# A change to a kernel

A Trainium2 kernel in raw Bass for eight cores. Each change is traced through the code before it is run; then its result is given, and at the end why.

## The inputs

The reference program's inputs, by name, type and shape, before any split over the cores:

~~~text
L0_attn_x: float32 [4, 1024, 128]
L0_attn_ln_w: float32 [128]
L0_attn_ln_b: float32 [128]
L0_attn_W_in: float32 [128, 512]
L0_attn_conv_w: float32 [256, 1, 4]
L0_attn_conv_b: float32 [256]
L0_attn_W_xproj: float32 [256, 136]
L0_attn_W_dt: float32 [8, 256]
L0_attn_b_dt: float32 [256]
L0_attn_A_log: float32 [256, 64]
L0_attn_D: float32 [256]
L0_attn_W_out: float32 [256, 128]
L0_ffn_wqkv: float32 [2, 128, 1536]
L0_ffn_q_scale: float32 [2, 64]
L0_ffn_k_scale: float32 [2, 64]
L0_ffn_wo: float32 [2, 512, 128]
L0_ffn_ln_g: float32 [2, 128]
L0_ffn_ln_b: float32 [2, 128]
L0_ffn_w1: float32 [2, 128, 682]
L0_ffn_b1: float32 [2, 682]
L0_ffn_w2: float32 [2, 341, 128]
L0_ffn_b2: float32 [2, 128]
L0_c: float32 [4, 128]
L0_wmod: float32 [128, 768]
~~~

## The kernel

This version passes the check below. Parts that the changes do not touch are left out, as marked.

~~~python
from contextlib import ExitStack
import numpy as np
import concourse.bass as bass
from concourse import mybir
F32 = mybir.dt.float32
BF16 = mybir.dt.bfloat16
ALU = mybir.AluOpType
ACT = mybir.ActivationFunctionType
AX = mybir.AxisListType.X
P = 128
BATCHES = 4
CORES = 8
# ... lines 13 to 15 left out
NC2 = L // BANK
# ... lines 17 to 22 left out
GRP = 32
NG = 2 * NS // GRP
LAYERS = 2
HEADS = 8
DH = 64
WIN = 64
PAIRS = HEADS // 2
INNER = HEADS * DH
HID = int(D * 4 * 2 / 3)
FB = 3
FROWS = [min(P, HID - P * f) for f in range(FB)]
OWN = 9 * WIN
REACH = LAYERS * (WIN + 2)
HALO = 4
LIVE = OWN + HALO
WARM = L - LIVE
OFF = L - OWN
LW = LIVE // NC2
KEPT = L - OWN
assert OWN - REACH + HALO >= KEPT and LIVE % NC2 == 0
AW = OWN + WIN
CW = AW // NC2
A0 = L - AW
NWIN = OWN // WIN
# ... lines 47 to 52 stand in the diff
TILES = BANK // P
T_BLOCKS = 4
T_PAIRS = T_BLOCKS // 2
# ... lines 56 to 72 left out
LN2 = float(np.log(2.0))
NORM_SHIFT = 20
# ... lines 75 to 82 left out
    def wait(self, k=None):
        self.eng.wait_ge(self.sem, self.k if k is None else k)
FFN_IN_ATTN = {7: [("wo", 0, 0)], 8: [("dev", 0, 0)], 9: [("var", 0, 0)], 11: [("norm", 0, 0)]}
FFN_BETWEEN = [[("ag", 0, 0), ("wo", 1, 0), ("ag", 0, 1), ("ag", 0, 2), ("dev", 1, 0), ("w2", 0, 0), ("var", 1, 0)],
# ... lines 87 to 96 stand in the diff
W2_BANKS = (3, 5)
def row_banks(ch, f, last):
    return (0, 1) if f == 1 and (ch == 0 or last) else (6, 7)
VECS = {"ln_w": 1, "ln_b": 1, "c": 1, "flag": 1, "conv_b": HALVES, "D": HALVES, "qk": 4 * LAYERS,
        "ln_g": LAYERS, "ln_b2": LAYERS, "b2": LAYERS, "b1": 2 * FB * LAYERS}
def adaln_block(nc, x, vecs, W_in, conv_w, W_xproj, W_dt, A_log, W_out, wqkv, wo, w1, w2, wmod,
                k_ident, k_centre, k_heads, k_spread, k_mask, k_tables, out):
    b_rows = nc.dram_tensor("b_rows", (NS, L), F32, kind="Internal").ap()
    c_rows = nc.dram_tensor("c_rows", (NS, UPRIGHT), F32, kind="Internal").ap()
    with ExitStack() as ctx:
        def sb(name, shape, dt=F32):
            return ctx.enter_context(nc.sbuf_tensor(name, shape, dt))
        def sem(name):
            return ctx.enter_context(nc.semaphore(name))
        ps = ctx.enter_context(nc.psum_tensor("ps", [P, 8, BANK], F32))
        def banks(first, n=NC2, rows=slice(0, P)):
            return ps[rows, first:first + n, :].rearrange("p a b -> p (a b)")
        ident = sb("ident", [P, P])
        ident16 = sb("ident16", [P, P], BF16)
        centre = sb("centre", [P, P])
        mean_col = sb("mean_col", [P, 1])
        ln_var = sb("ln_var", [P, NC2, CWIN])
        rstd = sb("rstd", [P, NC2, CWIN])
        minus_half = sb("minus_half", [P, 1])
        xT = sb("xT", [P, L])
        hres = sb("hres", [P, L])
        hf = sb("hf", [P, AW])
        lnA = sb("lnA", [P, L])
        lnB = sb("lnB", [P, L])
        fin = sb("fin", [P, AW])
        mod = sb("mod", [P, 6])
        gate = sb("gate", [P, 2])
        gtmp = sb("gtmp", [P, 2, 2])
        silu_c = sb("silu_c", [P, 1])
        vec_s = sb("vec_s", [P, sum(VECS.values())])
        at, col = {}, 0
        for name, width in VECS.items():
            at[name], col = vec_s[:, col:col + width], col + width
# ... lines 135 to 142 stand in the diff
        used = [0]
        def carve(n):
            a = arena[:, used[0]:used[0] + n]
            used[0] += n
            assert used[0] <= ARENA, used[0]
            return a
        def carve3(a, n):
            return carve(a * n).rearrange("p (a n) -> p a n", a=a)
        zs = carve3(HALVES, LIVE)
        zt = carve3(T_BLOCKS, DI)
        gated_t = carve3(T_BLOCKS, DI)
        up_C = [carve3(HALVES, UPRIGHT) for _ in range(2)]
        turned_C = [carve(2 * DI) for _ in range(TURNS)]
        xn = carve(L + TAPS - 1)
        w_in = carve(2 * DI)
        w_taps = carve3(TAPS, P)
        conv_cols = carve(TAPS)
        A = carve3(HALVES, NS)
        w_x = carve3(HALVES, RANK + 2 * NS)
# ... lines 162 to 193 left out
        first_weights = sb("first_weights", [P, 3 * INNER + 2 * INNER + PAIRS * D + 2 * HID + FB * D + 4 * AW])
# ... lines 195 to 198 left out
        weights = [layer_weights(take_first), layer_weights(carve)]
        w_qkv, w_rot, w_1 = ([w[k] for w in weights] for k in ("qkv", "rot", "1"))
        w_o = [w["o"].rearrange("p (a n) -> p a n", a=PAIRS) for w in weights]
        w_2 = [w["2"].rearrange("p (a n) -> p a n", a=FB) for w in weights]
        tables = [w["tables"].rearrange("p (a n) -> p a n", a=4) for w in weights]
        hs = carve(AW)
        fs = carve(AW)
        gbuf = carve3(FB, CW)
        abuf = carve3(FB, CW)
        qbd = carve(PAIRS * (NWIN + 1) * P).rearrange("p (a w n) -> p a w n", a=PAIRS, w=NWIN + 1)
        kT = carve3(PAIRS, AW)
        vtok = carve3(NWIN, INNER)
# ... lines 211 to 222 stand in the diff
        srec = carve3(2, PAIRS)
        fdev, fsq = lnB[:, 0:CW], lnB[:, BANK:BANK + CW]
        names = """consts_in mod_in mamba_in attn_in silu_c mod_ps mod_sb consts_ok prep_ok a_ok
            x_in ln_dev ln_sq ln_var_ps ln_eps ln_rstd ln_bc ln_kept hres_ok xn_ok xi_ps conv_ok xc_ps z_ps u_ok zs_ok
            dtr_ps dtr_ok bc_ps bc_ok b_out c_out c_in dt_ps sp_abs sp_y series_ok sp_ok du_ok up_free up_acc
# ... lines 228 to 234 stand in the diff
            vec_step act_step pool_step pool_series marks""".split()
        s = {n: sem(n) for n in names}
        b_in = [sem(f"b_in{k}") for k in range(ROWS_B)]
        norm_loads = [(centre[:], k_centre), (xT[:], x)]
        mod_loads = [(vec_s[:], vecs), (wmod_s, wmod), (ident[:], k_ident)]
# ... lines 240 to 261 left out
        def _(sp):
# ... lines 263 to 270 left out
            sp.dma_start(heads[:], k_heads).then_inc(s["consts_in"], 16)
# ... lines 272 to 290 left out
            for l in range(LAYERS):
                sp.wait_ge(s["v_ok"], ATILES * (l + 1) + 2)
                sp.dma_start(vtok[0:WIN, 1:NWIN:2, :], vtok[WIN:P, 0:NWIN - 1:2, :]).then_inc(s["v_moved"], 16)
                sp.dma_start(vtok[WIN:P, 1:NWIN:2, :], vtok[0:WIN, 2:NWIN:2, :]).then_inc(s["v_moved"], 16)
            for ch, (c0, c1) in enumerate(FCOLS):
                sp.wait_ge(s["end_ok"], ch + 1)
                sp.dma_start(out[:, c0 - WIN:c1 - WIN], xT[:, A0 + c0:A0 + c1]).then_inc(s["stored"], 16)
            sp.wait_ge(s["stored"], 16 * NC2)
        @block.tensor
        def _(pe):
# ... lines 301 to 305 left out
            def on_all_rows(bank, ch, width, tiles):
                for t in range(tiles):
                    mm = pe.matmul(ps[:, bank, t * width:(t + 1) * width],
                                   rstd[0:width, ch, t:t + 1].broadcast_to([width, P]), ident[0:width, 0:width],
# ... lines 310 to 321 left out
            def ln_roots(q):
                for ch in range(NC2):
                    pe.wait_ge(s["ln_rstd"], NC2 * q + ch + 1)
# ... lines 325 to 331 stand in the diff
            pe.wait_ge(s["silu_c"], 1)
            for j in range(6):
# ... lines 334 to 340 left out
            for ch in range(NC2):
                pe.wait_ge(s["xn_ok"], ch + 1)
                pe.matmul(ps[:, 2 + ch, :], w_in[:, P:DI], chunk(xn, ch, first=TAPS - 1), start=True, stop=True)\
                    .then_inc(s["xi_ps"], 1)
            for ch in range(NC2):
                for k in range(TAPS):
                    mm = pe.matmul(ps[:, ch, :], w_taps[:, k, :], chunk(xn, ch, first=k),
# ... lines 348 to 384 left out
            for b in range(T_BLOCKS):
                for m in range(HALVES):
                    mm = pe.matmul(ps[:, 5, b * NS:(b + 1) * NS], u[:, m, T0 + b * P:T0 + (b + 1) * P],
                                   w_x[:, m, RANK + NS:], start=(b == 0 and m == 0), stop=(m == HALVES - 1),
                                   skip_group_check=True)
# ... lines 390 to 414 left out
            def sum_pair(G, k):
                pe.wait_ge(s["ht_ok"], T_PAIRS * G + k + 1)
                pe.matmul(ps[:, k, :], ident[:], turned_C[(T_PAIRS * G + k) % TURNS], start=False, stop=False,
                          skip_group_check=True).then_inc(s["yt_acc"], 1)
            def sum_upright(G):
                pe.wait_ge(s["hc_ok"], G + 1)
                pe.wait_ge(s["dbu_ok"], min(G + 5, NS))
                pe.matmul(ps[:, UP_BANK, 0:HALVES * UPRIGHT], ident[:], up_C[G % 2].rearrange("p a n -> p (a n)"),
                          start=False, stop=False, skip_group_check=True).then_inc(s["y_up"], 1)
# ... lines 424 to 434 left out
            for k in range(T_PAIRS):
                pe.wait_ge(s["gated_t"], k + 1)
                for b in range(2):
                    for m in range(HALVES):
                        mm = pe.transpose(ps[:, 7 - 4 * k, m * DI + b * P:m * DI + (b + 1) * P],
                                          gated_t[:, 2 * k + b, m * P:(m + 1) * P], ident[:])
# ... lines 441 to 449 left out
            deviations(lambda ch: chunk(xT, ch, CW, A0), [(s["x1_ok"], ch + 1) for ch in range(NC2)])
            ln_variances(2)
            ln_roots(2)
# ... lines 453 to 459 stand in the diff
                pe.matmul(ps[:, st % 2, 0:c1 - c0], w_qkv[l][:, col:col + P], hs[:, c0:c1], start=True, stop=True)
                pe.matmul(ps[:, 2 + st % 2, 0:c1 - c0], w_rot[l][:, col:col + P], hs[:, c0:c1],
                          start=True, stop=True).then_inc(s["qk_ps"], 1)
            def values(l, t):
                n = ATILES * l + t
                pe.wait_ge(s["v_ok"], n + 1)
# ... lines 466 to 476 stand in the diff
                for w in range(max(ch * CWIN, 1), (ch + 1) * CWIN):
# ... lines 478 to 495 stand in the diff
                pe.wait_ge(s["exp_ok"], n + 1)
                if (w + 1) % CWIN in (0, 1):
                    pe.wait_ge(s["k_ok"], PAIRS * (NC2 * l + (w + 1) // CWIN + 1) + 1)
                pe.matmul(ps[:, n % 2, :], ident16[:], mask[:, min(w, 1), :], start=True, stop=False,
                          skip_group_check=True)
                for hp in range(PAIRS):
                    mm = pe.matmul(ps[:, n % 2, hp * P:(hp + 1) * P], qbd[:, hp, w + 1, :],
                                   kT[:, hp, w * WIN:(w + 2) * WIN], start=False, stop=True, skip_group_check=True)
                mm.then_inc(s["sim_ps"], 1)
            def turn(l, w):
# ... lines 506 to 508 left out
                for hp in range(PAIRS):
                    mm = pe.transpose(ps[:, 2 + n % 2, hp * P:(hp + 1) * P], pr[:, n % 2, hp * P:(hp + 1) * P], ident[:])
                mm.then_inc(s["pt_ps"], 1)
            def weigh(l, w):
# ... lines 513 to 522 left out
                mm.then_inc(s["o_ps"], 1)
            def ffn(l, what, ch, f):
                K = NC2 * l + ch
                c0, c1 = FCOLS[ch]
                width = c1 - c0
                if what == "wo":
                    pe.wait_ge(s["o_ok"], NWIN * l + c1 // WIN)
# ... lines 530 to 535 left out
                if what == "dev":
# ... lines 537 to 539 left out
                    pe.matmul(ps[:, 5, 0:width], centre[:], fs[:, c0:c1], start=True, stop=True).then_inc(s["f_dev"], 1)
                if what == "var":
                    pe.wait_ge(s["f_sq"], K + 1)
                    pe.wait_ge(s["f_kept"], K + 1)
                    variances(5, fsq, 0, WIN, width // WIN).then_inc(s["f_var"], 1)
                if what == "norm":
                    pe.wait_ge(s["f_rstd"], K + 1)
                    on_all_rows(5, ch, WIN, width // WIN).then_inc(s["f_bc"], 1)
                if what == "ag":
                    rows, o = FROWS[f], f * P
# ... lines 550 to 557 left out
                    pe.matmul(ps[0:rows, a_bank, 0:width], w_1[l][:, o:o + rows], fin[:, c0:c1], start=True, stop=True)
                    pe.matmul(ps[0:rows, g_bank, 0:width], w_1[l][:, HID + o:HID + o + rows], fin[:, c0:c1],
                              start=True, stop=True).then_inc(s["ag_ps"], 1)
                if what == "w2":
                    for k, rows in enumerate(FROWS):
                        pe.wait_ge(s["ff_ok"], FB * K + k + 1)
                        mm = pe.matmul(ps[:, W2_BANKS[ch], 0:width], w_2[l][0:rows, k, :], abuf[0:rows, k, 0:width],
                                       start=(k == 0), stop=(k == FB - 1))
                    mm.then_inc(s["w2_ps"], 1)
            pe.wait_ge(s["attn_in"], 32)
            pe.wait_ge(s["consts_in"], 16)
            pe.wait_ge(s["ident16_ok"], 1)
            for l in range(LAYERS):
                pe.wait_ge(weights_in[l], 16 * N_LOADS)
                pe.wait_ge(weights_ok[l], N_SCALED)
# ... lines 573 to 583 stand in the diff
                    for piece in FFN_IN_PROJ.get(st, ()):
                        if l:
                            ffn(l - 1, *piece)
                scores(l, 0)
                for g in range(NWIN + 3):
# ... lines 589 to 592 left out
                    for piece in FFN_IN_ATTN.get(g, ()):
# ... lines 594 to 598 left out
                    for j in LATE_INV_AT.get(g, ()):
                        inverse(l, PAIRS + j)
# ... lines 601 to 606 left out
        def _(act):
            own = Steps(act, s["act_step"])
            def ln_squares(q):
                width, tiles = LN_TILES[q]
                for ch in range(NC2):
                    act.wait_ge(s["ln_dev"], NC2 * q + ch + 1)
                    act.activation(lnB[:, ch * BANK:ch * BANK + width * tiles], ps[:, 4 + ch, 0:width * tiles],
                                   ACT.Square).then_inc(s["ln_sq"], 1)
            def ln_eps(q):
                width, tiles = LN_TILES[q]
                for ch in range(NC2):
                    act.wait_ge(s["ln_var_ps"], NC2 * q + ch + 1)
                    act.activation(ln_var[0:width, ch, 0:tiles], ps[0:width, 6 + ch, 0:tiles], ACT.Identity,
                                   bias=epsv[0:width, 0:1]).then_inc(s["ln_eps"], 1)
# ... lines 621 to 626 left out
            for m, src, ready in ((1, u[:, 1, :], (s["conv_ok"], 1)), (0, banks(0), (s["xc_ps"], NC2))):
                act.wait_ge(*ready)
                act.activation(u[:, m, :], src, ACT.Silu, bias=at["conv_b"][:, m:m + 1]).then_inc(s["u_ok"], 1)
# ... lines 630 to 634 left out
            def rows_copy(ch):
                act.wait_ge(s["bc_ps"], ch + 1)
                act.copy(bc[:, ch * BANK:(ch + 1) * BANK], ps[:, 4 + ch, :]).then_inc(s["bc_ok"], 1)
            for m in range(HALVES):
# ... lines 639 to 642 left out
                act.activation(spY[:, m, :], spY[:, m, :], ACT.Exp, scale=-1.0).then_inc(s["sp_y"], 1)
            act.wait_ge(s["sp_y"], HALVES)
            table(act, LOG)
            for m in range(HALVES):
                act.activation(spL[:, m, :], spY[:, m, :], ACT.Ln, bias=epsv[:, 1:2]).then_inc(s["sp_ok"], 1)
            act.wait_ge(s["z_ps"], 1)
            act.copy(zt.rearrange("p a n -> p (a n)"), banks(6)).then_inc(s["zs_ok"], 1)
# ... lines 650 to 653 left out
            act.copy(C_cols.rearrange("p a n -> p (a n)"), ps[:, 5, 0:T_BLOCKS * NS]).then_inc(s["ct_ok"], 1)
            def decays(G, m):
                if G:
                    act.wait_ge(s["h_ok"], HALVES * (G - 1) + m + 1)
                act.activation(decay(m), steps[:, m, :], ACT.Exp, scale=A[:, m, G:G + 1]).then_inc(s["da_ok"], 1)
            def turned_outputs(G, k):
# ... lines 660 to 664 left out
                for b in range(2):
                    o = act.activation(turned_C[n % TURNS][:, b * DI:(b + 1) * DI], bank[:, b * DI:(b + 1) * DI], ACT.Copy,
                                       scale=C_cols[:, 2 * k + b, G:G + 1])
# ... lines 668 to 690 left out
            act.copy(zs[:, :, UPRIGHT:UPRIGHT + 2 * P], ps[:, 7, :].rearrange("p (a n) -> p a n", a=HALVES))\
                .then_inc(s["gated"], 1)
            ln_squares(2)
            ln_eps(2)
# ... lines 695 to 728 stand in the diff
                act.wait_ge(s["prob_ok"], n + 1)
                for hp in range(PAIRS):
                    cols = slice(hp * P, (hp + 1) * P)
                    e = act.activation(ex[:, n % 2, cols], ps[:, n % 2, cols], ACT.Exp, bias=nmax[:, n % 2, hp:hp + 1],
                                       scale=qinv[:, w + 1, hp:hp + 1])
                e.then_inc(s["exp_ok"], 1)
            def turned(l, w):
                n = NWIN * l + w
                act.wait_ge(s["pt_ps"], n + 3)
                act.wait_ge(s["o_ps"], n + 1)
                act.copy(pT[:, n % 2, :], ps[:, 2 + n % 2, :]).then_inc(s["pt_ok"], 1)
            def ffn(l, what, ch, f):
                K = NC2 * l + ch
                width = FCOLS[ch][1] - FCOLS[ch][0]
                if what == "dev":
                    act.wait_ge(s["f_dev"], K + 1)
                    act.activation(fsq[:, 0:width], ps[:, 5, 0:width], ACT.Square).then_inc(s["f_sq"], 1)
                if what == "var":
                    act.wait_ge(s["f_var"], K + 1)
                    tiles = width // WIN
                    act.activation(ln_var[0:WIN, ch, 0:tiles], ps[0:WIN, 5, 0:tiles], ACT.Identity,
                                   bias=epsv[0:WIN, 0:1]).then_inc(s["f_eps"], 1)
                if what == "ag":
                    rows = FROWS[f]
# ... lines 753 to 755 left out
                    act.activation(gbuf[0:rows, f, 0:width], ps[0:rows, row_banks(ch, f, l == LAYERS - 1)[1], 0:width],
                                   ACT.Gelu, bias=b1s[0:rows, l, 1, f:f + 1]).then_inc(s["g_ok"], 1)
            def prepare_weights(l, part):
                if part == 0:
                    act.wait_ge(weights_in[l], 16 * N_LOADS)
                if part < 2:
                    act.copy(head_halves(w_rot[l])[:, :, part, :], head_halves(w_qkv[l])[:, :, 1 - part, :])\
                        .then_inc(weights_ok[l], 1)
                else:
                    t = part - 2
                    act.activation(tables[l][:, t, :], tables[l][:, t, :], ACT.Copy, scale=qv[:, l, t:t + 1])\
                        .then_inc(weights_ok[l], 1)
            for name in ("v_ok", "sq_ok", "exp_ok", "pt_ok"):
# ... lines 769 to 782 stand in the diff
                        if l:
# ... lines 784 to 796 stand in the diff
                        table(act, GELU)
                    for piece in FFN_IN_ATTN.get(g, ()):
# ... lines 799 to 805 left out
        def _(dve):
            own = Steps(dve, s["vec_step"])
            def ln_cols(q, ch):
                width, tiles = LN_TILES[q]
                return slice(ch * BANK, ch * BANK + width * tiles)
# ... lines 811 to 815 left out
            def ln_end(q, dst, scale, shift, inc, off=0, chunks=range(NC2)):
                width, tiles = LN_TILES[q]
                n = width * tiles
                for ch in chunks:
                    cols = ln_cols(q, ch)
# ... lines 821 to 829 left out
                    else:
                        dve.tensor_scalar(part, lnA[:, cols], scale, shift, ALU.mult, ALU.add).then_inc(s[inc], 1)
# ... lines 832 to 866 left out
            dve.tensor_copy(ident16[:], ident[:]).then_inc(s["ident16_ok"], 1)
# ... lines 868 to 883 left out
            dve.tensor_copy(dtr[0:RANK], banks(2, rows=slice(0, RANK))).then_inc(s["dtr_ok"], 1)
# ... lines 885 to 974 left out
            for ch in range(NC2):
                cols = slice(WARM + ch * LW, WARM + (ch + 1) * LW)
                dve.wait_ge(s["mix_ps"], ch + 1)
                dve.scalar_tensor_tensor(xT[:, cols], ps[:, 4 + ch, 0:LW], gate[:, 0:1], xT[:, cols],
                                         ALU.mult, ALU.add).then_inc(s["x1_ok"], 1)
            ln_keep(2)
            dve.sem_inc(s["halves_ok"], 2)
            for name in ("k_ok", "f_out", "o_ok"):
                dve.sem_inc(s[name], 1)
            dve.memset(hs[DH:P, 0:1], 0.0)
            def shift(ch):
                c0, c1 = ch * CW, (ch + 1) * CW
# ... lines 987 to 1010 stand in the diff
                if k == 1:
                    own.wait()
                    own.done(dve.tensor_tensor(t, t, y, ALU.mult))
                if k == 2:
                    own.wait()
                    own.done(dve.scalar_tensor_tensor(y, t, -3.0, y, ALU.add, ALU.mult))
# ... lines 1017 to 1037 stand in the diff
                dve.wait_ge(s["qcol_ps"], NC2 * l + ch + 1)
                w0, w1 = max(ch * CWIN, 1), (ch + 1) * CWIN
                own.done(dve.tensor_copy(qinv[:, w0:w1, :], ps[:, 4 + ch, (w0 - ch * CWIN) * PAIRS:CWIN * PAIRS]
                                         .rearrange("p (w a) -> p w a", a=PAIRS)))
            def scaled(l, f):
# ... lines 1043 to 1049 stand in the diff
                n = NWIN * l + w
                dve.wait_ge(s["sim_ps"], n + 1)
                m = nmax[:, n % 2, :]
# ... lines 1053 to 1066 left out
            def head_out(l, w):
                dve.wait_ge(s["o_ps"], NWIN * l + w + 3)
                dve.tensor_copy(oT[:, :, w * WIN:(w + 1) * WIN],
                                ps[:, 4, 0:PAIRS * WIN].rearrange("p (a i) -> p a i", i=WIN)).then_inc(s["o_ok"], 1)
            def ffn(l, what, ch, f):
                K = NC2 * l + ch
                c0, c1 = FCOLS[ch]
                width = c1 - c0
                if what == "wo":
                    dve.wait_ge(s["wo_ps"], K + 1)
                    dve.tensor_tensor(hf[:, c0:c1], hf[:, c0:c1], ps[:, WO_BANKS[ch], 0:width], ALU.add).then_inc(s["attn_ok"], 1)
# ... lines 1078 to 1080 left out
                    dve.tensor_copy(fs[DH:P, a:b], hf[DH:P, a - 1:b - 1]).then_inc(s["fs_ok"], 1)
# ... lines 1082 to 1092 left out
                if what == "ag":
                    rows = FROWS[f]
# ... lines 1095 to 1098 left out
                    dve.scalar_tensor_tensor(abuf[0:rows, f, 0:width],
                                             ps[0:rows, row_banks(ch, f, l == LAYERS - 1)[0], 0:width],
                                             b1s[0:rows, l, 0, f:f + 1], gbuf[0:rows, f, 0:width], ALU.add, ALU.mult)\
                        .then_inc(s["ff_ok"], 1)
                if what == "w2":
                    dve.wait_ge(s["w2_ps"], K + 1)
                    dve.scalar_tensor_tensor(hf[:, c0:c1], ps[:, W2_BANKS[ch], 0:width], at["b2"][:, l:l + 1], hf[:, c0:c1],
# ... lines 1106 to 1109 left out
                    else:
                        dve.scalar_tensor_tensor(xT[:, A0 + c0:A0 + c1], hf[:, c0:c1], gate[:, 1:2],
                                                 xT[:, A0 + c0:A0 + c1], ALU.mult, ALU.add).then_inc(s["end_ok"], 1)
            for ch in range(NC2):
                ln_end(2, hf, mod[:, 4:5], mod[:, 3:4], "batch_ok", off=WIN, chunks=(ch,))
                dve.wait_ge(s["batch_ok"], ch + 1)
# ... lines 1116 to 1126 stand in the diff
                    if st == QUERY_NORMS_AT + 1:
                        query_norms(l, 0)
                    for piece in FFN_IN_PROJ.get(st, ()):
                        if l:
                            ffn(l - 1, *piece)
# ... lines 1132 to 1147 stand in the diff
                        query_norms(l, 1)
                    for j in LATE_INV_AT.get(g, ()):
                        scaled(l, PAIRS + j)
                    for piece in FFN_IN_ATTN.get(g, ()):
# ... lines 1152 to 1160 left out
        def _(pool):
# ... lines 1162 to 1166 left out
                                       minus_half[0:width, 0:1].broadcast_to([width, tiles]), ALU.pow)\
                        .then_inc(s["ln_rstd"], 1)
# ... lines 1169 to 1175 stand in the diff
            pool.wait_ge(weights_in[0], 16 * N_LOADS)
            for a in range(2):
# ... lines 1178 to 1218 left out
            pool.memset(kT[:, :, 0:WIN - HALO], 0.0)
            pool.memset(qbd, 0.0).then_inc(s["qbd_ok"], 1)
            layer_norm(2)
            pool.sem_inc(s["raw_ok"], 2)
# ... lines 1223 to 1232 stand in the diff
                    q0, rows, win = FCOLS[ch][0], slice(0, DH), "p (w i) -> p w i"
                    pool.wait_ge(s["qbd_ok"], 1)
                    pool.tensor_tensor(qbd[rows, hp, q0 // WIN:c1 // WIN, 0:WIN],
                                       qcos[rows, st % 2, q0 - c0:c1 - c0].rearrange(win, i=WIN),
                                       qsin[rows, st % 2, q0 - c0:c1 - c0].rearrange(win, i=WIN), ALU.add)\
                        .then_inc(s["raw_ok"], 1)
            def probs(l, w):
                n = NWIN * l + w
                pool.wait_ge(s["rsum_ok"], n + 1)
                pool.wait_ge(s["pt_ps"], n + 1)
                pool.tensor_tensor(pr[:, n % 2, :].rearrange("p (a j) -> p a j", j=P),
                                   ex[:, n % 2, :].rearrange("p (a j) -> p a j", j=P),
                                   srec[:, n % 2, :].unsqueeze(2).broadcast_to([P, PAIRS, P]),
# ... lines 1246 to 1272 left out
def columns(v):
    return np.ascontiguousarray(v.reshape(-1, P).T)
def packed_vectors(a, batch, part):
    half = DH // 2
    qk = []
    for l in range(LAYERS):
        for name in ("L0_ffn_q_scale", "L0_ffn_k_scale"):
            v = a[name][l]
            qk += [np.tile(v, 2), np.tile(np.concatenate([v[half:], v[:half]]), 2)]
    b1 = np.zeros((LAYERS, 2, FB, P), np.float32)
    for p in range(2):
        for f, rows in enumerate(FROWS):
            b1[:, p, f, :rows] = a["L0_ffn_b1"][:, p * HID + f * P:p * HID + f * P + rows]
    named = {"ln_w": a["L0_attn_ln_w"], "ln_b": a["L0_attn_ln_b"], "c": a["L0_c"][batch],
             "flag": np.full(P, float(part > 0), np.float32), "conv_b": a["L0_attn_conv_b"],
             "D": a["L0_attn_D"], "qk": np.stack(qk), "ln_g": a["L0_ffn_ln_g"],
             "ln_b2": a["L0_ffn_ln_b"], "b2": a["L0_ffn_b2"], "b1": b1}
    return np.concatenate([columns(named[n]) for n in VECS], 1)
# ... lines 1291 to 1302 stand in the diff
    prev = np.where(j >= i, np.float32(0), no)
    usual, first = np.concatenate([prev, own], 1), np.concatenate([np.full_like(own, no), own], 1)
    mask = np.stack([np.concatenate([usual if part else first] * PAIRS, 1), np.concatenate([usual] * PAIRS, 1)], 1)
    mask = np.concatenate([mask, mask], 0).astype(np.float32)
    half = np.arange(0, DH, 2, dtype=np.float32)
    freq = np.float32(1.0) / np.float32(10000.0) ** (half / np.float32(DH))
    t = np.arange(AW, dtype=np.float32) + (part * (L - OWN) - WIN)
    angle = t[:, None] * freq[None, :]
    base = (half + np.float32(0.4 * DH)) / np.float32(1.4 * DH)
    power = (t - L // 2) / np.float32(WIN // 2)
    scale = base[None, :] ** power[:, None]
    angle, scale = (np.concatenate([a, a], 1).T for a in (angle, scale))
    sign = np.where(np.arange(DH) < DH // 2, -1.0, 1.0).astype(np.float32)[:, None]
    cos, sin = np.cos(angle), np.sin(angle) * sign
    tables = np.stack([cos * scale * 8, sin * scale * 8, cos / scale, sin / scale], 1)
    tables = np.concatenate([tables, tables], 0).astype(np.float32)
    return {"k_ident": ident, "k_centre": centre, "k_heads": heads, "k_spread": spread, "k_mask": mask,
# ... lines 1320 to 1330 left out
    for core in range(CORES):
# ... lines 1332 to 1345 left out
    for core in range(CORES):
# ... lines 1347 to 1353 left out
~~~

## The check

Each version is built for the chip and then run in the instruction-level simulator with its race detector on. The run must end, and the outputs must be finite and agree with the reference within bounds. A version can fail by a data race, a semaphore race, a deadlock, NaN or inf, wrong values, a read of memory that it has not written, or a refusal by the build. The simulator fills memory that was never written with NaN and refuses most reads of bytes that still belong to an earlier tile.

## Change 1, to the kernel above

~~~diff
--- before.py
+++ after.py
@@ -47,6 +47,7 @@
 CWIN = CW // WIN
 ATILES = AW // P
 BLOCKS = 2 * PAIRS
+SQUARES = 2 * PAIRS
 STEPS = NC2 * BLOCKS
 CCOLS = [(WIN - HALO, CW), (CW, AW)]
 FCOLS = [(WIN, CW), (CW, AW)]
@@ -87,10 +88,11 @@
                [("ag", 0, 0), ("wo", 1, 0), ("ag", 0, 1), ("dev", 1, 0), ("ag", 0, 2), ("var", 1, 0), ("w2", 0, 0)]]
 FFN_IN_PROJ = {0: [("norm", 1, 0)], 1: [("ag", 1, 0)], 3: [("ag", 1, 1)], 4: [("ag", 1, 2)], 6: [("w2", 1, 0)]}
 VALUES_AT = {8: (0, 1), 9: (2,), 10: (3,), 11: (4,)}
-ACT_NORM_AT = {8: 0, 11: 1, 12: 2}
-DVE_NORM_AT = {9: (0, 1), 10: (2, 3), 11: (4,), 12: (5,)}
+ACT_NORM_AT = 8
+DVE_NORM_AT = {9: (0, 1), 10: (2, 3)}
 QUERY_NORMS_AT = 12
-INV_AT = (13, 14, 15, 16)
+INV_AT = {12: (0, 1), 13: (2, 3)}
+SCALED_AT = {13: (0, 1), 14: (2, 3)}
 LATE_INV_AT = {1: range(0, 4)}
 PREPARE_AT = range(11, 17)
 WO_BANKS = (5, 4)
@@ -135,8 +137,8 @@
         qv = at["qk"].rearrange("p (l a) -> p l a", a=4)
         b1s = at["b1"].rearrange("p (l a f) -> p l a f", a=2, f=FB)
         epsv = sb("epsv", [P, 4])
-        heads = sb("heads", [P, BLOCKS, 3 * GRP])
-        unhead = sb("unhead", [P, BLOCKS, P], BF16)
+        heads = sb("heads", [P, 2, GRP])
+        unhead = sb("unhead", [P, P])
         mask = sb("mask", [P, 2, BANK], BF16)
         ARENA = 35700
         arena = sb("arena", [P, ARENA])
@@ -211,12 +213,11 @@
         oT = carve3(PAIRS, OWN)
         qcos = carve3(2, CW)
         qsin = carve3(2, CW)
-        qsq = carve3(2, CW)
+        qsq = carve3(SQUARES, CW)
         ex, pT, pr = (carve3(2, BANK) for _ in range(3))
         nlog = carve(CW)
         ninv = carve(CW)
         nrest = carve(CW)
-        nparts = carve(CW // 2).bitcast(BF16)
         nmax = carve3(2, PAIRS)
         qinv = carve3(NWIN + 1, PAIRS)
         ssum = carve3(2, PAIRS)
@@ -228,7 +229,7 @@
             ct_ps ct_ok dbu_ok dbp_ok tail_ok da_ok h_ok hc_ok y_acc ht_ps ht_ok yt_acc y_up silu_z gated gated_t back_ps gated_up
             mix_ps x1_ok batch_ok
             ident16_ok qbd_ok w0_in w1_in w0_ok w1_ok hs_ok v_ps v_ok v_moved qk_ps sq_ok ss_ps halves_ok raw_ok
-            norm_log norm_exp norm_min norm_hi norm_rest norm_mid norm_ok inv_ps qcol_ps q_ok k_ok
+            norm_log norm_exp norm_min inv_ps qcol_ps q_ok k_ok
             sim_ps max_ok exp_ok sum_ok rsum_ok prob_ok pt_ps pt_ok o_ps o_ok wo_ps attn_ok fs_ok
             f_dev f_sq f_kept f_var f_eps f_rstd f_bc f_norm f_in ag_ps g_ok ff_ok w2_ps f_out
             end_ok stored
@@ -325,7 +326,7 @@
                     on_all_rows(6 + ch, ch, *LN_TILES[q]).then_inc(s["ln_bc"], 1)
             def chunk(ap, ch, width=BANK, first=0):
                 return ap[:, first + ch * width:first + (ch + 1) * width]
-            for name in ("ss_ps", "pt_ps", "o_ps"):
+            for name in ("pt_ps", "o_ps"):
                 pe.sem_inc(s[name], 2)
             deviations(lambda ch: chunk(xT, ch), [(s["x_in"], 16 * len(norm_loads))] * NC2)
             ln_variances(0)
@@ -453,7 +454,7 @@
             def project(l, st):
                 ch, j = st // BLOCKS, st % BLOCKS
                 c0, c1 = CCOLS[ch]
-                col = (j % 2) * INNER + (j // 2) * P
+                col = (j // PAIRS) * INNER + (j % PAIRS) * P
                 if j == 0:
                     pe.wait_ge(s["hs_ok"], NC2 * l + ch + 1)
                 pe.wait_ge(s["halves_ok"], STEPS * l + st + 1)
@@ -466,11 +467,15 @@
                 pe.matmul(ps[:, 6 + n % 2, :], hs[:, t * P:(t + 1) * P], w_qkv[l][:, 2 * INNER:],
                           start=True, stop=True).then_inc(s["v_ps"], 1)
             def norms(l, st):
-                ch, j = st // BLOCKS, st % BLOCKS
-                pe.wait_ge(s["sq_ok"], STEPS * l + st + 3)
+                ch, kind = st // BLOCKS, st % BLOCKS // PAIRS
+                first = st - st % PAIRS
+                pe.wait_ge(s["sq_ok"], STEPS * l + first + PAIRS)
                 width = CCOLS[ch][1] - CCOLS[ch][0]
-                pe.matmul(ps[0:3 * GRP, 4 + ch, 0:width], heads[:, j, :], qsq[:, st % 2, 0:width],
-                          start=(j == 0), stop=(j == BLOCKS - 1)).then_inc(s["ss_ps"], 1)
+                for hp in range(PAIRS):
+                    mm = pe.matmul(ps[hp * GRP:(hp + 1) * GRP, 4 + ch, 0:width], heads[:, kind, :],
+                                   qsq[:, (first + hp) % SQUARES, 0:width], start=(kind == 0), stop=(kind == 1),
+                                   skip_group_check=True)
+                mm.then_inc(s["ss_ps"], 1)
             def query_norms(l, ch):
                 pe.wait_ge(s["norm_min"], NC2 * l + ch + 1)
                 c0 = CCOLS[ch][0]
@@ -478,18 +483,19 @@
                     cols = slice(w * WIN - c0, (w + 1) * WIN - c0)
                     for h in range(2):
                         mm = pe.matmul(ps[h * DH:(h + 1) * DH, 4 + ch, w % CWIN * PAIRS:(w % CWIN + 1) * PAIRS],
-                                       ninv[0:2 * BLOCKS, cols], ident[0:2 * BLOCKS, h:2 * BLOCKS:4],
+                                       ninv[:, cols], ident[:, h:P:GRP],
                                        start=True, stop=True)
                 mm.then_inc(s["qcol_ps"], 1)
             def inverse(l, f):
                 ch, hp = f // PAIRS, f % PAIRS
-                pe.wait_ge(s["norm_ok"], NC2 * l + ch + 1)
+                pe.wait_ge(s["norm_min"], NC2 * l + ch + 1)
+                rows = slice(hp * GRP, (hp + 1) * GRP)
                 if f > 1:
                     pe.wait_ge(s["k_ok"], NC2 * PAIRS * l + f)
                 else:
                     pe.wait_ge(s["v_ok"], ATILES * (l + 1) + 2)
                 width = CCOLS[ch][1] - CCOLS[ch][0]
-                pe.matmul(ps[:, 6 + f % 2, 0:width], unhead[0:3 * GRP, 2 * hp + 1, :], nparts[0:3 * GRP, 0:width],
+                pe.matmul(ps[:, 6 + f % 2, 0:width], unhead[rows, :], ninv[rows, 0:width],
                           start=True, stop=True).then_inc(s["inv_ps"], 1)
             def scores(l, w):
                 n = NWIN * l + w
@@ -573,11 +579,11 @@
                 for st in range(STEPS + 1):
                     if st < STEPS:
                         project(l, st)
-                    if st in INV_AT:
-                        inverse(l, st - min(INV_AT))
+                    for f in INV_AT.get(st, ()):
+                        inverse(l, f)
                     for t in VALUES_AT.get(st, ()):
                         values(l, t)
-                    if st >= 1:
+                    if st and st % PAIRS == 0:
                         norms(l, st - 1)
                     if st == QUERY_NORMS_AT:
                         query_norms(l, 0)
@@ -695,34 +701,26 @@
             def squares(l, st):
                 n = STEPS * l + st
                 act.wait_ge(s["qk_ps"], n + 1)
-                act.wait_ge(s["ss_ps"], n + 1)
+                if n >= SQUARES:
+                    act.wait_ge(s["ss_ps"], (n - SQUARES) // PAIRS + 1)
                 width = CCOLS[st // BLOCKS][1] - CCOLS[st // BLOCKS][0]
-                act.activation(qsq[:, st % 2, 0:width], ps[:, st % 2, 0:width], ACT.Square).then_inc(s["sq_ok"], 1)
+                act.activation(qsq[:, st % SQUARES, 0:width], ps[:, st % 2, 0:width], ACT.Square).then_inc(s["sq_ok"], 1)
             def value_copy(l, t):
                 n = ATILES * l + t
                 act.wait_ge(s["v_ps"], n + 1)
                 act.copy(vtok[:, 2 * t, :], ps[:, 6 + n % 2, :]).then_inc(s["v_ok"], 1)
-            def norm_piece(l, ch, k):
+            def norm_roots(l, ch):
                 K, width = NC2 * l + ch, CCOLS[ch][1] - CCOLS[ch][0]
-                rows = slice(0, 3 * GRP)
-                if k == 0:
-                    act.wait_ge(s["ss_ps"], STEPS * l + BLOCKS * (ch + 1) + 2)
-                    if K:
-                        act.wait_ge(s["norm_ok"], K)
-                    act.activation(nlog[rows, 0:width], ps[rows, 4 + ch, 0:width], ACT.Ln, scale=float(2 ** NORM_SHIFT),
-                                   bias=epsv[rows, 2:3]).then_inc(s["norm_log"], 1)
-                    act.wait_ge(s["norm_log"], K + 1)
-                    act.activation(ninv[rows, 0:width], nlog[rows, 0:width], ACT.Exp, scale=-0.5,
-                                   bias=epsv[rows, 3:4]).then_inc(s["norm_exp"], 1)
-                if k == 1:
-                    act.wait_ge(s["norm_min"], K + 1)
-                    if ch:
-                        act.wait_ge(s["inv_ps"], PAIRS * (NC2 * l + 1))
-                    act.copy(nparts[rows, 0:width], ninv[rows, 0:width]).then_inc(s["norm_hi"], 1)
-                if k == 2:
-                    act.wait_ge(s["norm_rest"], K + 1)
-                    rows = slice(0, 2 * GRP)
-                    act.copy(nparts[rows, 0:width], nrest[rows, 0:width]).then_inc(s["norm_mid"], 1)
+                act.wait_ge(s["ss_ps"], 2 * (K + 1))
+                if K:
+                    act.wait_ge(s["norm_min"], K)
+                    act.wait_ge(s["qcol_ps"], K)
+                    act.wait_ge(s["inv_ps"], PAIRS * K)
+                act.activation(nlog[:, 0:width], ps[:, 4 + ch, 0:width], ACT.Ln, scale=float(2 ** NORM_SHIFT),
+                               bias=epsv[:, 2:3]).then_inc(s["norm_log"], 1)
+                act.wait_ge(s["norm_log"], K + 1)
+                act.activation(ninv[:, 0:width], nlog[:, 0:width], ACT.Exp, scale=-0.5,
+                               bias=epsv[:, 3:4]).then_inc(s["norm_exp"], 1)
             def exps(l, w):
                 n = NWIN * l + w
                 act.wait_ge(s["max_ok"], n + 1)
@@ -769,14 +767,14 @@
                 act.sem_inc(s[name], 2)
             for l in range(LAYERS):
                 for st in range(STEPS + 1):
-                    if st == min(ACT_NORM_AT):
+                    if st == ACT_NORM_AT:
                         table(act, LOG_EXP)
                     if st < STEPS:
                         squares(l, st)
                     for t in VALUES_AT.get(st, ()):
                         value_copy(l, t)
-                    if st in ACT_NORM_AT:
-                        norm_piece(l, 0, ACT_NORM_AT[st])
+                    if st == ACT_NORM_AT:
+                        norm_roots(l, 0)
                     if l + 1 < LAYERS and st in PREPARE_AT:
                         prepare_weights(l + 1, st - min(PREPARE_AT))
                     for piece in FFN_IN_PROJ.get(st, ()):
@@ -784,13 +782,9 @@
                             ffn(l - 1, *piece)
                 for g in range(NWIN + 3):
                     if g == 0:
-                        norm_piece(l, 1, 0)
-                    if g == 1:
-                        norm_piece(l, 1, 2)
+                        norm_roots(l, 1)
                     if g < NWIN:
                         exps(l, g)
-                    if g == 0:
-                        norm_piece(l, 1, 1)
                     if 2 <= g < NWIN + 2:
                         turned(l, g - 2)
                     if g == NWIN + 2:
@@ -987,24 +981,25 @@
                 dve.tensor_copy(hs[0:DH, c0:c1], hf[0:DH, c0:c1])
                 c0 = max(c0, 1)
                 dve.tensor_copy(hs[DH:P, c0:c1], hf[DH:P, c0 - 1:c1 - 1]).then_inc(s["hs_ok"], 1)
+            def second_heads(n):
+                return n // BLOCKS * PAIRS + min(n % BLOCKS, PAIRS) if n > 0 else 0
             def halves(l, st):
                 ch, j = st // BLOCKS, st % BLOCKS
                 n = STEPS * l + st
-                t = 2 * (j % 2)
+                t = 2 * (j // PAIRS)
                 c0, c1 = CCOLS[ch]
                 if st == 0:
                     dve.wait_ge(weights_ok[l], N_SCALED)
                 dve.wait_ge(s["sq_ok"], n + 3)
                 dve.wait_ge(s["raw_ok"], n + 1)
-                if st % 2 == 0 and n:
-                    dve.wait_ge(s["q_ok"], n // 2)
+                if second_heads(n - 1) > 0:
+                    dve.wait_ge(s["q_ok"], second_heads(n - 1))
                 dve.tensor_tensor(qcos[:, st % 2, 0:c1 - c0], ps[:, st % 2, 0:c1 - c0], tables[l][:, t, c0:c1], ALU.mult)
                 dve.tensor_tensor(qsin[:, st % 2, 0:c1 - c0], ps[:, 2 + st % 2, 0:c1 - c0], tables[l][:, t + 1, c0:c1],
                                   ALU.mult).then_inc(s["halves_ok"], 1)
             def norm_piece(l, ch, k):
                 K, width = NC2 * l + ch, CCOLS[ch][1] - CCOLS[ch][0]
-                rows = slice(0, 3 * GRP)
-                x, y, t = ps[rows, 4 + ch, 0:width], ninv[rows, 0:width], nrest[rows, 0:width]
+                x, y, t = ps[:, 4 + ch, 0:width], ninv[:, 0:width], nrest[:, 0:width]
                 if k == 0:
                     dve.wait_ge(s["norm_exp"], K + 1)
                     own.done(dve.tensor_tensor(t, x, y, ALU.mult))
@@ -1017,21 +1012,13 @@
                 if k == 3:
                     own.wait()
                     dve.tensor_scalar(y, y, -0.5, 1e12, ALU.mult, ALU.min).then_inc(s["norm_min"], 1)
-                if k == 4:
-                    dve.wait_ge(s["norm_hi"], K + 1)
-                    dve.tensor_tensor(t, y, nparts[rows, 0:width], ALU.subtract).then_inc(s["norm_rest"], 1)
-                if k == 5:
-                    third = slice(GRP, 2 * GRP)
-                    dve.wait_ge(s["norm_mid"], K + 1)
-                    dve.tensor_tensor(nparts[third, 0:width], nrest[third, 0:width], nparts[third, 0:width],
-                                      ALU.subtract).then_inc(s["norm_ok"], 1)
             def second_head(l, st):
                 ch, j = st // BLOCKS, st % BLOCKS
                 q0, (c0, c1) = FCOLS[ch][0], CCOLS[ch]
                 rows, win = slice(DH, P), "p (w i) -> p w i"
                 dve.wait_ge(s["qbd_ok"], 1)
                 dve.wait_ge(s["halves_ok"], STEPS * l + st + 3)
-                dve.tensor_tensor(qbd[rows, j // 2, q0 // WIN:c1 // WIN, WIN:],
+                dve.tensor_tensor(qbd[rows, j, q0 // WIN:c1 // WIN, WIN:],
                                   qcos[rows, st % 2, q0 - c0:c1 - c0].rearrange(win, i=WIN),
                                   qsin[rows, st % 2, q0 - c0:c1 - c0].rearrange(win, i=WIN), ALU.add).then_inc(s["q_ok"], 1)
             def query_norms(l, ch):
@@ -1043,7 +1030,7 @@
                 ch, hp = f // PAIRS, f % PAIRS
                 c0, c1 = CCOLS[ch]
                 dve.wait_ge(s["inv_ps"], NC2 * PAIRS * l + f + 1)
-                dve.wait_ge(s["raw_ok"], STEPS * l + ch * BLOCKS + 2 * hp + 4)
+                dve.wait_ge(s["raw_ok"], STEPS * l + ch * BLOCKS + PAIRS + hp + 3)
                 kk = kT[:, hp, c0:c1]
                 dve.tensor_tensor(kk, kk, ps[:, 6 + f % 2, 0:c1 - c0], ALU.mult).then_inc(s["k_ok"], 1)
             def row_max(l, w):
@@ -1116,11 +1103,11 @@
                 shift(ch)
             for l in range(LAYERS):
                 for st in range(STEPS + 1):
-                    if st in INV_AT:
-                        scaled(l, st - min(INV_AT))
+                    for f in SCALED_AT.get(st, ()):
+                        scaled(l, f)
                     if st < STEPS:
                         halves(l, st)
-                    if st % 2:
+                    if 0 < (st - 1) % BLOCKS + 1 <= PAIRS and st:
                         second_head(l, st - 1)
                     for k in DVE_NORM_AT.get(st, ()):
                         norm_piece(l, 0, k)
@@ -1132,16 +1119,12 @@
                 for g in range(NWIN + 3):
                     if g == 0:
                         row_max(l, 0)
-                    if g == 1:
-                        norm_piece(l, 1, 4)
                     if 1 <= g <= NWIN:
                         row_sum(l, g - 1)
                         row_rec(l, g - 1)
                     if g == 0:
                         for k in range(4):
                             norm_piece(l, 1, k)
-                    if g == 1:
-                        norm_piece(l, 1, 5)
                     if g + 1 < NWIN:
                         row_max(l, g + 1)
                     if g == min(LATE_INV_AT):
@@ -1169,7 +1152,7 @@
             pool.memset(minus_half[:], -0.5).then_inc(s["pool_step"], 1)
             pool.wait_ge(s["pool_step"], 1)
             pool.wait_ge(s["mod_in"], 16 * len(mod_loads))
-            pool.dma_start(unhead[0:3 * GRP], k_spread).then_inc(s["attn_in"], 16)
+            pool.dma_start(unhead[:], k_spread).then_inc(s["attn_in"], 16)
             pool.dma_start(mask[:], k_mask).then_inc(s["attn_in"], 16)
             for q in range(2):
                 layer_norm(q)
@@ -1223,10 +1206,10 @@
             pool.sem_inc(s["prob_ok"], 2)
             def raw(l, st):
                 ch, j = st // BLOCKS, st % BLOCKS
-                hp, n = j // 2, STEPS * l + st
+                hp, n = j % PAIRS, STEPS * l + st
                 c0, c1 = CCOLS[ch]
                 pool.wait_ge(s["halves_ok"], n + 3)
-                if j % 2:
+                if j >= PAIRS:
                     pool.tensor_tensor(kT[:, hp, c0:c1], qcos[:, st % 2, 0:c1 - c0], qsin[:, st % 2, 0:c1 - c0], ALU.add)\
                         .then_inc(s["raw_ok"], 1)
                 else:
@@ -1291,12 +1274,12 @@
 def constants(part):
     ident = np.eye(P, dtype=np.float32)
     centre = ident - np.float32(1.0 / P)
-    heads = np.zeros((P, BLOCKS, 3 * GRP), np.float32)
-    for j in range(BLOCKS):
-        for h in range(2):
-            for r in range(3):
-                heads[h * DH:(h + 1) * DH, j, r * GRP + 2 * j + h] = 1.0
-    spread = np.ascontiguousarray(heads.transpose(2, 1, 0))
+    heads = np.zeros((P, 2, GRP), np.float32)
+    spread = np.zeros((P, P), np.float32)
+    for h in range(2):
+        for kind in range(2):
+            heads[h * DH:(h + 1) * DH, kind, 2 * kind + h] = 1.0
+        spread[2 + h::GRP, h * DH:(h + 1) * DH] = 1.0
     no = np.float32(-1.0e30)
     i, j = np.arange(WIN)[:, None], np.arange(WIN)[None, :]
     own = np.where(j <= i, np.float32(0), no)
~~~

### Trace

1. Hunks in order.
- Constants: `SQUARES = 8` is added. `ACT_NORM_AT` becomes one step, the DVE pieces shrink to k = 0..3, `INV_AT` moves to steps 12 and 13, and `SCALED_AT` is 13 and 14.
- `heads` becomes [128, 2, 32] and `unhead` becomes fp32 [128, 128].
- `qsq` grows from 2 to 8 slots, and `nparts` is dropped.
- Six `norm_*` semaphores are dropped.
- `ss_ps` loses its initial +2.
- `project`: column order is now four query pairs, then four key pairs.
- `norms`: four matmuls per call into bank 4+ch, one 32-row quadrant each, called at steps 4, 8, 12 and 16, with a new `sq_ok` wait.
- `query_norms` and `inverse`: operands are indexed by 32-row groups.
- ACT: `squares` has a new `ss_ps` wait and 8 slots. `norm_roots` replaces `norm_piece`.
- DVE: `halves`, `norm_piece`, `second_head` and `scaled` follow the new order.
- Pool: the `unhead` load and `raw` indices change. Host: `heads` and `spread` are rebuilt.

2. Sizes. AW = 576 + 64 = 640, so CW = 320, CWIN = 5, ATILES = 5, BLOCKS = 8, STEPS = 16. CCOLS = (60, 320) and (320, 640). The arena gains 6·320 columns and loses 160. Its total cannot be formed because carves are left out.

3. New matmul shapes. The output `ps[hp * GRP:(hp + 1) * GRP, 4 + ch, 0:width]` has M = 32 and starts at partition 0, 32, 64 or 96, so each is a legal column tile. Does `start=(kind == 0)` of one pair wipe another pair's sum? The Trainium skill's PSUM page says a first matmul clears its bank only on the quadrants it writes. Each hp has its own quadrant, so kind 1 adds to kind 0 correctly.

4. Does anything else write the norm bank between kinds? For layer 1, `FFN_IN_PROJ` uses bank 5 at step 0 (norm) and step 6 (w2). `row_banks(1, f, False)` gives 6 and 7. Bank 4 is used at steps 4 and 8, and bank 5 by norms only from step 12. At step 12, `project` waits for `halves` 10, which follows the step-6 DVE read of bank 5 in DVE order. No clash appears.

5. `norms` against `squares`. The writer is `act.activation(qsq[:, st % SQUARES, 0:width], ...).then_inc(s["sq_ok"], 1)`. The reader loops over hp and reads slots `(first + hp) % SQUARES`, so it needs squares first to first+3. Its wait is `pe.wait_ge(s["sq_ok"], STEPS * l + first + PAIRS)`. What does `sq_ok` start at?

6. Before the layer loop, ACT runs `for name in ("v_ok", "sq_ok", "exp_ok", "pt_ok"):` with `act.sem_inc(s[name], 2)`. So `sq_ok` begins at 2, and square n completes at value n+3. The removed line agreed: `STEPS * l + st + 3`. DVE still uses `dve.wait_ge(s["sq_ok"], n + 3)`. The new threshold at l = 0, first = 0 is 4, which is met after squares 0 and 1. All four would need 6.

7. Could another wait cover squares 2 and 3? At step 4 the PE runs `project(0, 4)` first, with `halves_ok >= 5`. `halves_ok` also starts at 2 (`dve.sem_inc(s["halves_ok"], 2)`), so halves 0, 1 and 2 are done. Halves 2 waited for `sq_ok >= 5`, which covers square 2. Halves 3 is not required, so square 3 is uncovered. `INV_AT` and `VALUES_AT` have no entry at step 4, and layer 0 has no FFN pieces there.

8. Square 3 needs only `qk_ps >= 4`, i.e. `project(0, 3)`. The PE can go from `project(0, 4)` straight to reading slot 3 while ACT is still writing it. These are different engines, and nothing orders this read after that write.

9. Middle trip, step 8, first = 4: the wait is `sq_ok >= 8`, so squares 0..5. `project(0, 8)` requires halves 6, hence square 6. `values` waits for `v_ok` ≥ 1 and 2, already met by the initial 2. Square 7 is unordered.

10. Last trip, step 16, first = 12: the wait is `sq_ok >= 16`, so squares 0..13. `project` is not called at step 16. The last one, `project(0, 15)`, requires halves 13. Squares 14 and 15 both follow matmuls the PE has just issued, and the PE then reads their slots 6 and 7. `inverse` at steps 12 and 13 waits for `norm_min`, `v_ok` and `k_ok` of earlier work, none of which follows square 15. The gap is widest here.

11. The reverse hazard on `qsq`. `squares` waits for `ss_ps >= (n - 8) // 4 + 1` once n ≥ 8. With no initial value, n = 8 needs norms call 1, which read slots 0..3. That direction closes.

12. Deadlock? ACT `norm_roots(0, 0)` at step 8 needs `ss_ps >= 2`, from PE step 8. The PE gets there on halves 6. PE `inverse` f = 2 at step 13 needs `k_ok >= 2`, given by DVE `scaled(0, 0)` at its step 13, which needs `inv_ps` from PE step 12. No cycle is seen.

13. `second_head` runs at DVE steps 1..4 and 9..12, so j is 0..3. `halves` n waits for `second_heads(n - 1)`: n = 2 gives 1, n = 8 gives 4, n = 16 gives 8. Each count covers the last `second_head` reader of slot n%2.

14. `inverse` reads `ninv[rows]` and `unhead[rows, :]` at start partitions 0, 32, 64 and 96. Host `spread[2 + h::GRP]` picks the key rows, and `ident[:, h:P:GRP]` picks query rows 0, 32, 64, 96 (+h). In `heads`, kind 0 fills columns 0–1 and kind 1 columns 2–3. These agree, and all 128 norm rows are written.

15. Weighing. The decisive fault is the `sq_ok` threshold, two too low for a semaphore that starts at 2. It leaves one square unordered at steps 4 and 8, and two at step 16. The missing order exists on every schedule, so a race detector should report the PE read of `qsq` against the ACT write at the first `norms` call. Stale values would be only a consequence. The forecast is a data race.

Verdict before the run: it fails with a data race (chance of passing: 4 in 100).

### Result

The version failed with a data race.

~~~text
RaceCondition: Single-core race (core 0)
READ(arena) without proper synchronization with prior op WRITE(arena) which is Activation instruction #419, but this READ is only synchronized with Activation instructions through #418.
Prior Instruction I-3319 : ACT Activation wait:S[qk_ps]>=4 out=[dt.float32@arena_set+26730:[[35700, 128], [1, 260]]] in=[dt.float32@ps_set+512:[[4096, 128], [1, 260]], 0, 1, 0] func=ActivationFunctionType.Square  update:S[sq_ok]++1
Current Instruction I-1683 :  PE Matmult out=[dt.float32@ps_set+395264:[[4096, 32], [1, 260]]] in=[dt.float32@arena_set+26730:[[35700, 128], [1, 260]], dt.float32@heads_set:[[64, 128], [1, 32]]] start_tensor_calc=True stop_tensor_calc=False tile_size=(128, 32) tile_position=(0, 96)  update:S[ss_ps]++1
~~~

## Trying a fix

Step 6 of the trace found this. In the message, ACT's square 3 waits for `qk_ps` >= 4 and writes `arena` at 26730; PE's matmul at `tile_position=(0, 96)` is hp = 3 and reads it, synchronized only through #418. The `norms` wait must count `sq_ok`'s initial 2.

~~~diff
--- before.py
+++ after.py
@@ -470,5 +470,5 @@
                 ch, kind = st // BLOCKS, st % BLOCKS // PAIRS
                 first = st - st % PAIRS
-                pe.wait_ge(s["sq_ok"], STEPS * l + first + PAIRS)
+                pe.wait_ge(s["sq_ok"], STEPS * l + first + PAIRS + 2)
                 width = CCOLS[ch][1] - CCOLS[ch][0]
                 for hp in range(PAIRS):
~~~

Square first + 3 raises `sq_ok` to STEPS * l + first + 6, exactly the new threshold, so all four slots are written before any of the reads, at every call. The longer wait closes no cycle: that square needs only matmuls already issued and the previous `ss_ps` count. The counts of `k_ok`, `raw_ok` and `q_ok` already allow for their starting values. The remaining risk is a second fault in the regrouped norms or a left-out line. Chance of passing: 88 in 100.

The patched version failed with a data race.

~~~text
PsumBankConflict: PSUM bank conflict (core 0): PE WRITE(ps) and the earlier DVE READ(ps) both use PSUM bank 0, partitions 0-31, and nothing orders them: the earlier instruction is DVE instruction #451 and engine PE is only synchronized with DVE instructions through #450. Two engines may not access one 2048-byte PSUM bank within the same 32-partition quadrant at the same time, reads included and whether or not their bytes overlap (here partitions 0-127 on DVE and 0-127 on PE): the bank is one single-ported RAM per partition and the hardware does not arbitrate. On trn2 the NEFF runs to completion and NRT reports TRAINIUM_NC_ERROR_TYPE_PSUM_COLLISION (NRT_EXEC_COMPLETED_WITH_ERR, code 1004), a colliding read can return corrupted data and a colliding Activation or DVE write is mostly dropped; measured for every pairing of a PE write, an Activation read or write and a DVE read or write in one block, clean across quadrants and across banks. Order the two with a semaphore wait, or put them on different banks. (neuron-cc's scheduler fences such pairs, in a pass concourse does not run; Tile s
~~~

### A second try, on top of the first

The first fault is gone; another one that it hid now shows. PE writes PSUM bank 0 while DVE #451 still reads it, and PE is ordered only through #450. The message is cut before the instructions; they are likely `scores(l, 0)` and the `qcos` product of `halves(l, 14)`. `scores(l, 0)` waits for `k_ok` >= 5 at l = 0, which starts at 1 and is met by `scaled(l, 3)`. The old DVE ran that at step 16, after `halves` 14 and 15. `SCALED_AT` runs it at step 14, ahead of both, and `project(l, 15)` covers only `halves` 13. A repair must order the scores after both. `scores(l, 1)` writes bank 1, so one `halves_ok` wait ahead of the scores covers the same slip there and keeps the earlier scaling.

~~~diff
--- before.py
+++ after.py
@@ -591,4 +591,5 @@
                         if l:
                             ffn(l - 1, *piece)
+                pe.wait_ge(s["halves_ok"], STEPS * (l + 1) + 2)
                 scores(l, 0)
                 for g in range(NWIN + 3):
~~~

`halves(l, 15)` raises `halves_ok` to STEPS * l + 18, which is the new threshold, so the PE starts the scores after DVE's last projection reads of banks 0 to 3. It needs only square 15, Pool's `raw` 13 and matmuls already issued before the wait, so no cycle forms. The remaining risk is one more ordering that the moved `scaled` calls used to give, or wrong numbers from the fp32 inverse path. Chance of passing: 85 in 100.

The patched version passed the check.

The passing run confirms both waits together; it was not run on a chip. The `sq_ok` wait alone left the bank conflict. The patch cures both faults and keeps the change, but at l = 0 the first scores write bank 0 and need only `halves` 14, so waiting for 15 orders them after one step more than bank 0 needs. "`scores(l, 1)` writes bank 1" holds at l = 0 only: NWIN is 9, so at l = 1 it writes bank 0. "It needs only square 15" omits `halves`' `q_ok` wait.

## Why change 1 failed

A wait must count from the semaphore's starting value; this follows from `act.sem_inc(s[name], 2)` and the `norms` threshold. Before the change, `STEPS * l + st + 3` carried that offset.

The second rule is the Trainium skill's PSUM page: two engines must not use one bank in one quadrant at the same time. `scores` had no wait of its own for the `halves` reads. The late `scaled` calls gave it that order through `k_ok`, until `SCALED_AT` moved them.

The Trainium skill's overview says engines run in parallel and order only through semaphores. A chip can read old `arena` bytes here.

The trace in hindsight. The forecast was right. Steps 5 to 8 decided it, and the message gives the same pair, square 3 against the first `norms` call.

Step 1 is false in "Six `norm_*` semaphores are dropped": four go, `norm_hi`, `norm_rest`, `norm_mid` and `norm_ok`.

The counts in steps 7, 9 and 10 hold. Step 12 of the PE is rightly missing from step 15's list: `inverse` waits there for `v_ok` ≥ 7, given after square 11 on ACT.

The result settles step 8's missing order; the gaps of steps 9 and 10 were not reported by themselves. The trace never examined `scores`, where the moved `scaled` calls opened a second gap. The first try's run reported a PE write against a DVE read in bank 0, which fits that gap, and the patched version closes it.

To carry over. When a change batches several producer steps under one semaphore wait, recompute the threshold from the semaphore's initial count and the last producer read. When work moves earlier in an engine's order, check which other waits relied on its old position.
